# A change to a kernel

A Trainium2 kernel in raw Bass. Each change is traced through the code before it is run; then its result is given, and at the end why.

## The inputs

The reference program's inputs, by name, type and shape:

~~~text
L0_attn_x: float32 [2, 2048, 512]
L0_attn_norm_scale: float32 [512]
L0_attn_in_proj_w: float32 [512, 2312]
L0_attn_conv_weight: float32 [4, 1024]
L0_attn_conv_bias: float32 [1024]
L0_attn_A_log: float32 [8]
L0_attn_dt_bias: float32 [8]
L0_attn_D: float32 [1024]
L0_attn_out_proj_w: float32 [1024, 512]
L0_ffn_router_w: float32 [64, 512]
L0_ffn_router_bias: float32 [64]
L0_ffn_gate_w: float32 [64, 128, 512]
L0_ffn_up_w: float32 [64, 128, 512]
L0_ffn_down_w: float32 [64, 512, 128]
L0_ffn_sh_gate_w: float32 [2, 512, 512]
L0_ffn_sh_up_w: float32 [2, 512, 512]
L0_ffn_sh_down_w: float32 [2, 512, 512]
~~~

## The kernel

This version passes the check below. Parts that the changes do not touch are left out, as marked.

~~~python
from contextlib import ExitStack
import concourse.bass as bass
from concourse import mybir
ALU = mybir.AluOpType
ACT = mybir.ActivationFunctionType
F32 = mybir.dt.float32
F32R = mybir.dt.float32r
BF16 = mybir.dt.bfloat16
U32 = mybir.dt.uint32
AX_X = mybir.AxisListType.X
P = 128
BATCH, SEQ, D = 2, 2048, 512
T = BATCH * SEQ
# ... lines 14 to 16 left out
ROW = D + 2 * K + 1
R_WEIGHT, R_SLOT, R_TOKEN = D, D + K, D + 2 * K
FS = 1024
CF = FS // P
TILES = T // P
LN_EPS, RMS_EPS = 1e-5, 1e-6
BR = 512
NR = T // BR
TR = BR // P
BS = 256
NS = T // BS
TS = BS // P
UN = CF // 2
POS = 3 * UN
XB = 3
PIECE = 2048
SHW = 2 * KD * FS + CF * D
PIECES = SHW // PIECE
PAIRS = E // 2
# ... lines 36 to 42 stand in the diff
HR = 3
FROM_MEMORY = range(2, 12)
OWN = ["late_loaded", "x_stored", "added", "merged", "merged_near", "slots_cleared", "acc_cleared", "last_read"] + [
    f"rows_sent{u}" for u in range(HR)]
DI, NH, DS, CONV = 1024, 8, 128, 4
HP = DI // NH
CI = DI // P
BM = 256
NM = T // BM
TM = BM // P
XM = 3
LO_AT = 32
CR = LO_AT + NH
PROJ = 2 * DI + NH + 2 * DS
SPLIT_COL = NH + 6 * P
IN_WIDTHS = [NH] + [2 * P] * ((PROJ - NH) // (2 * P))
SHARED_AT = 2 * 4 * SHW
HS_AT = SHARED_AT + 8384
ROUTED_AT = HS_AT + 41792
LINE = 256
def is_(n, value):
    return isinstance(n, int) and n == value
def wait(engine, sem, value):
    if not is_(value, 0):
        engine.wait_ge(sem, value)
def wait_apart(c, ne, *waits):
    waits = [(sem, value if isinstance(value, int) else ne.to_reg(value)) for sem, value in waits if not is_(value, 0)]
    ne.wait_ge(c.built, c.BUILT)
    for sem, value in waits:
# ... lines 72 to 74 left out
class Region:
    def __init__(self, nc, tag, first):
        self.nc, self.tag, self.next = nc, tag, first
    def __call__(self, name, shape, dt=F32, like=None, past=0):
# ... lines 79 to 81 left out
        if like is not None:
            self.next += (like + past - self.next) % LINE
        at = self.next
        self.next += (size + 31) // 32 * 32
        return self.nc.alloc_sbuf_tensor_at(f"{self.tag}_{name}", shape, dt, offset=at)
# ... lines 87 to 98 left out
def make_constants(nc, c, pool):
    built = c.built
    g = nc.gpsimd
    g.memset(c.ones[:], 1.0).then_inc(built, 1)
# ... lines 103 to 107 left out
    g.memset(c.picks[:], 0.0).then_inc(built, 1)
# ... lines 109 to 113 left out
    g.affine_select(out=c.upto[:], in_=c.ones[:], compare_op=ALU.is_ge, fill=0.0, base=0,
                    pattern=[[1, P]], channel_multiplier=-1).then_inc(built, 1)
    g.affine_select(out=c.before[:], in_=c.ones[:], compare_op=ALU.is_ge, fill=0.0, base=-1,
# ... lines 117 to 119 left out
    g.affine_select(out=c.picks[:], in_=c.picks[:], compare_op=ALU.not_equal, fill=1.0, base=0,
# ... lines 121 to 124 left out
    g.affine_select(out=c.picks[:], in_=c.picks[:], compare_op=ALU.not_equal, fill=1.0, base=-LO_AT,
# ... lines 126 to 132 left out
    g.tensor_copy(c.ones_bf[:], c.ones[:]).then_inc(built, 1)
# ... lines 134 to 136 left out
def ffn(nc, tag, c, sems, src, acc, xg, turned, shw, routw, routb, ew, first_token, clear_slots, merge_all, prior=None):
# ... lines 138 to 146 left out
    with ExitStack() as ctx:
# ... lines 148 to 150 left out
        f.follow, f.sems = None, {}
        def sem(name):
            f.sems[name] = sems(name)
            return f.sems[name]
        sb = Region(nc, tag, c.first_byte)
        w_hi, w_lo = sb("w_hi", [P, SHW], F32R), sb("w_lo", [P, SHW], F32R)
        w_at, gap = c.first_byte, LINE - 64
        sb = Region(nc, tag, c.first_byte + SHARED_AT)
        hts_hi, hts_lo = [None, None], [None, None]
        hts_hi[0], hts_lo[0] = sb("hts_hi0", [P, KD, BS], F32R, w_at, gap), sb("hts_lo0", [P, KD, BS], F32R, w_at, gap)
        sb = Region(nc, tag, c.first_byte + HS_AT)
# ... lines 162 to 188 left out
        rows = [ex(f"rows{u}", [P, ROW]) for u in range(EU)]
# ... lines 190 to 222 left out
        rows_loaded, w_loaded = [sem(f"rows_loaded{u}") for u in range(EU)], [sem(f"w_loaded{u}") for u in range(EU)]
# ... lines 224 to 226 left out
        added, merged, merged_near, last_read = sem("added"), sem("merged"), sem("merged_near"), sem("last_read")
# ... lines 228 to 259 left out
        pair_added, block_added, n = {}, {}, 0
# ... lines 261 to 270 left out
        block_added[NS - 2] = ALL_ADDED + 32
        def sync(sp):
# ... lines 273 to 277 left out
            def load_pair(q):
                u = q % EU
                if q < EU:
                    for v in range(HR):
                        sp.wait_ge(rows_sent[v], 16 * TR * K * len(range(v, NR, HR)))
                    sp.wait_ge(routed, 1)
                    sp.wait_ge(acc_cleared, 16 * CLEARS)
                else:
                    sp.wait_ge(xt_full, q - EU + 1)
                    sp.wait_ge(weight_ready, q - EU + 1)
                sp.dma_start(rows[u][:], xg_q[q]).then_inc(rows_loaded[u], 16)
                if q >= EU:
                    sp.wait_ge(y_full, q - EU + 1)
                sp.dma_start(w[u][:], ew[q]).then_inc(w_loaded[u], 16)
# ... lines 292 to 298 left out
            def load_turned(b):
                for v in range(2):
                    sp.wait_ge(turned_stored[v], 32 * (KD // 2) * stored(b // 2))
                sp.wait_ge(up_full, (b - 1) * UN)
# ... lines 303 to 313 left out
            def load_router():
                sp.dma_start(r_raw, routw.rearrange("p (k e) -> p k e", k=KD)).then_inc(small_loaded, 16)
                sp.dma_start(rbias[:], routb.to_broadcast([P, E])).then_inc(small_loaded, 16)
# ... lines 317 to 331 left out
            def program():
# ... lines 333 to 345 left out
                for b in range(NS):
                    if b + 1 < NR:
# ... lines 348 to 351 left out
                    if b < NR:
                        store_turned(b, 0)
                    if 1 <= b <= NR + 1:
                        sp.wait_ge(acc_ready, b * TS)
                        sp.dma_start(acc_s[b - 1], xs[:, (b - 1) % XB, :, :]).then_inc(x_stored, 16)
                    if b < NR:
                        for k in range(1, KD):
                            store_turned(b, k)
# ... lines 360 to 379 stand in the diff
        def gpsimd(pool):
            g_ = nc.gpsimd
            def inv_std(r):
                for at, n in [(0, TS), (TS, TS)] if r == 0 else [(r * TR, TR)]:
                    pool.wait_ge(var_ready, norms(at))
                    g_.tensor_tensor(rstd[:, at:at + n], var_eps[:, at:at + n], c.neg_half[:, 0:n],
                                     ALU.pow).then_inc(rstd_ready, 1)
            def send_rows(r, first, count):
                if first == 0:
                    wait_apart(c, g_, (slots_cleared, 16 if clear_slots else 0), (slot_ready, r + 1))
                for at in range(first, first + count):
                    j = at // K
                    g_.indirect_dma_start(
                        out=xg, out_offset=bass.IndirectOffsetOnAxis(ap=slot_now[r % HR][:, at:at + 1], axis=0),
                        in_=hr[r % HR][:, j, :], in_offset=None, bounds_check=SLOTS - 1,
                        oob_is_err=False).then_inc(rows_sent[r % HR], 16)
            def clear_acc(i):
                first = (NR + 1) * BS
                n = (2 * HALF - first) // (CLEARS * P)
                at = first + i * n * P
                pool.dma_start(acc[at:at + n * P, :].rearrange("(p a) d -> p a d", p=P),
                               zeros[:, 0:D].unsqueeze(1).to_broadcast([P, n, D])).then_inc(acc_cleared, 16)
            def add_block(b, before):
                pool.wait_ge(acc_ready, (b + 1) * TS)
                if before:
                    pool.wait_ge(added, before)
                pool.dma_start(acc_s[b], xs[:, b % XB, :, :], accum_op=ALU.add).then_inc(added, 16)
            def add_pair(q, before):
                wait_apart(c, g_, (y_ready, q + 1), (row_no_ready, q + 1), (added, before))
                g_.indirect_dma_start(
                    out=acc, out_offset=bass.IndirectOffsetOnAxis(ap=row_no[:, q:q + 1], axis=0),
                    in_=y[q % EY][:], in_offset=None, bounds_check=2 * HALF - 1, oob_is_err=True,
                    compute_op=ALU.add).then_inc(added, 16)
            def merge(first, rows, done):
                pool.dma_start(acc[first:first + rows, :], acc[HALF + first:HALF + first + rows, :], accum_op=ALU.add,
                               max_dma_last_dim=8192).then_inc(done, 16)
            def early():
                inv_std(0)
            def program():
# ... lines 419 to 422 left out
                if clear_slots:
                    n = SLOTS // P
                    pool.wait_ge(w_lo_done, PIECES)
# ... lines 426 to 441 stand in the diff
                        clear_acc(b - 1)
                pool.wait_ge(acc_cleared, 16 * CLEARS)
                pool.wait_ge(x_stored, 16 * (NR + 1))
                before, freed = 0, None
                for g in range(NS * POS):
                    b, q = sends_block(g), begins(g)
                    if b is not None:
                        add_block(b, before)
                        before, freed = block_added[b], b + XB
# ... lines 451 to 457 left out
                pool.wait_ge(added, ALL_ADDED)
                if f.follow:
                    f.follow.pool.first()
                add_block(NS - 3, ALL_ADDED)
                pool.wait_ge(hs_mid, own(NS - 1) * TS)
                last = xs[:, (NS - 1) % XB, :, :]
# ... lines 464 to 472 stand in the diff
                    pool.wait_ge(merged_near, 16)
# ... lines 474 to 482 stand in the diff
        def scalar(act):
            a = nc.scalar
            def split(o):
# ... lines 486 to 489 left out
                a.activation(w_hi[:, i * PIECE:(i + 1) * PIECE], stage[slot_of[o]], ACT.Copy).then_inc(w_hi_done, 1)
            def normed(b):
# ... lines 492 to 499 left out
                for j in range(TS):
                    at = b * TS + j
                    a.activation(hs[:, j, :], rows_of[:, j, :], ACT.Identity,
                                 bias=neg_mean[:, at:at + 1]).then_inc(hs_mid, 1)
                for j in range(TS):
                    at = b * TS + j
                    act.wait_ge(hs_mid, own(b) * TS - TS + j + 1)
                    a.activation(hs[:, j, :], hs[:, j, :], ACT.Identity,
                                 scale=rstd[:, at:at + 1]).then_inc(hs_ready, 1)
            def turned_s(b, half):
                act.wait_ge(ts_full, 2 * own(b) - 1 + half)
                a.activation(hts_hi[b % 2][:, 2 * half:2 * half + 2, :], turned_in(b, half)[:, :, :], ACT.Copy).then_inc(hts_hi_ready, 1)
# ... lines 512 to 516 left out
            def product_hi(i):
# ... lines 518 to 520 left out
                a.activation(act_hi[:, i % 2, :, :], prod[:, i % 2, :, :], ACT.Copy).then_inc(act_hi_ready, 1)
            def turned_r(r, k):
# ... lines 523 to 528 left out
                a.activation(htr_hi[:, k % 2, :], p_x0[:], ACT.Copy).then_inc(htr_hi_ready, 1)
            def turn_logits(r):
# ... lines 531 to 534 left out
                a.activation(logit_t[:], p_x1[:], ACT.Copy).then_inc(logit_t_ready, 1)
# ... lines 536 to 538 left out
            def rows_out(q):
                act.wait_ge(xt_full, q + 1)
                a.activation(xt[:, q % 2, :, :], p_x0[:, :].rearrange("p (k t) -> p k t", k=KD), ACT.Copy).then_inc(xt_ready, 1)
# ... lines 542 to 546 left out
            def expert_out(q):
                act.wait_ge(y_full, q + 1)
                if q >= EY:
                    act.wait_ge(added, pair_added[q - EY])
                a.activation(y[q % EY][:], p_x2[:], ACT.Copy).then_inc(y_ready, 1)
# ... lines 552 to 571 left out
            def program():
# ... lines 573 to 581 left out
                a.activation(r_both[:, :, 0, :], r_view, ACT.Copy).then_inc(r_split, 1)
# ... lines 583 to 619 left out
        def tensor(pe):
# ... lines 621 to 653 left out
            def down(i):
                b, u = divmod(i, UN)
                pe.wait_ge(act_ready, i + 1)
                if b == 0 and u % 2 == 0:
                    pe.wait_ge(w_lo_done, order.index(UN + u // 2) + 1)
# ... lines 659 to 703 left out
            def turn_rows(q):
                pe.wait_ge(rows_loaded[q % EU], 16 * (q // EU + 1))
# ... lines 706 to 710 left out
            def expert_gate_up(q):
                pe.wait_ge(xt_ready, q + 1)
                pe.wait_ge(w_loaded[q % EU], 16 * (q // EU + 1))
# ... lines 714 to 797 left out
        def vector(dve):
            v = nc.vector
            steps = [0]
            def link(ins):
                steps[0] += 1
                ins.then_inc(dve_step, 1)
                dve.wait_ge(dve_step, steps[0])
# ... lines 805 to 828 left out
            def norm_apply(r):
# ... lines 830 to 832 left out
                for j in range(TR):
                    at = r * TR + j
# ... lines 835 to 879 left out
            def assign_weights(r):
# ... lines 881 to 886 left out
                v.tensor_tensor(hr[u][:, :, R_WEIGHT:R_WEIGHT + K], weight[:],
                                wsum[:].unsqueeze(2).to_broadcast([P, TR, K]), ALU.mult).then_inc(slot_ready, 1)
# ... lines 889 to 903 left out
            def finish(b):
                dve.wait_ge(down_done, (b + 1) * UN)
# ... lines 906 to 911 left out
            def know(q):
                u = q % EU
                token = rows[u][:, R_TOKEN:R_TOKEN + 1]
                dve.wait_ge(rows_loaded[u], 16 * (q // EU + 1))
# ... lines 916 to 955 left out
            def program():
# ... lines 957 to 969 left out
                for b in range(NS):
                    for u in range(UN):
                        i, g = b * UN + u, b * POS + 3 * u
                        routes, turns = b < NR, b + 1 < NS and b + 1 not in FROM_MEMORY
                        if routes and u == 0 and b > 0:
                            norm_apply(b)
                        if u == 0 and 1 <= b <= NR:
                            assign_slots(b - 1)
                        if u == 1 and 1 <= b <= NR:
                            assign_weights(b - 1)
                            if b == NR:
# ... lines 981 to 1001 left out
                        if b + 1 < NR and u == 1:
# ... lines 1003 to 1010 left out
                        if f.follow and b == NS - 1:
                            f.follow.dve.early(u)
                finish(NS - 1)
# ... lines 1014 to 1016 left out
        f.sp, f.pool, f.act, f.pe, f.dve = (
            sync(nc.sync), gpsimd(nc.gpsimd), scalar(nc.scalar), tensor(nc.tensor), vector(nc.vector))
        f.up_full, f.down_done, f.acc_ready, f.added, f.ts_full, f.act_hi_ready, f.y_full = (
            up_full, down_done, acc_ready, added, ts_full, act_hi_ready, y_full)
        f.TURNED = 2 * own(NS - 1)
        f.BEFORE_LAST_ADDED, f.ALL_ADDED = block_added[NS - 2], ALL_ADDED
        return f
def mamba(nc, c, s, src, dst, ins, prior):
# ... lines 1025 to 1033 left out
    SLOT_OF = [0, 1, 2, 3, 0, 1, 2, 3, 2, 0, 1, 0, 1, 0]
# ... lines 1035 to 1039 left out
    J_DT, J_C, J_B, J_TOK, J_CUM = 0, 1, 2, 3, 6
# ... lines 1041 to 1043 left out
    RING = [job for job in range(JOBS) if job not in IN_X + IN_Y]
    with ExitStack() as ctx:
        def ps(name, shape, dt=F32):
            return ctx.enter_context(nc.psum_tensor(f"m_{name}", shape, dt))
        def sem(name):
            return s(f"m_{name}")
        sb = Region(nc, "m", c.first_byte + ROUTED_AT)
        w_at, gap = c.first_byte, LINE - 64
        wi_a = (sb("wi_a_hi", [P, KD, SPLIT_COL - NH], F32R, w_at), sb("wi_a_lo", [P, KD, SPLIT_COL - NH], F32R, w_at))
        w_dt = sb("w_dt", [P, KD, CR], F32R)
        h, bt = sb("h", [P, TM, D]), sb("bt", [P, BM])
        ht_hi, ht_lo = sb("ht_hi", [P, KD, BM], F32R, w_at, gap), sb("ht_lo", [P, KD, BM], F32R, w_at, gap)
        sb.next += (w_at - sb.next) % LINE
        both, x = Region(nc, "m", sb.next), [None] * XM
        stage = [sb("stage0", [P, KD * 2 * P]), sb("stage1", [P, KD * 2 * P])]
        y_hi, y_lo = [both("y_hi0", [P, CI, P], F32R)], [both("y_lo0", [P, CI, P], F32R)]
        nscale, convw, convb, dskip = sb("nscale", [P, KD]), sb("convw", [P, CI, CONV]), sb("convb", [P, CI]), sb("dskip", [P, CI])
        dtb, a_neg = sb("dtb", [P, NH]), sb("a_neg", [P, NH])
# ... lines 1062 to 1080 stand in the diff
        wi_b_hi = sb("wi_b_hi", [P, B_PIECES, KD, 2 * P], F32R)
        wo_hi = sb("wo_hi", [P, CI, D], F32R)
        both = Region(nc, "m", sb.next)
        gate = sb("gate", [P, CI, BM])
# ... lines 1085 to 1088 left out
        xt = sb("xt", [P, CI, BM])
        sb = Region(nc, "m", c.first_byte + SHARED_AT)
        both = Region(nc, "m", sb.next)
        ssm = sb("ssm", [P, CI, HALO + BM])
        stage += [both("stage2", [P, KD * 2 * P]), both("stage3", [P, KD * 2 * P])]
        sb = Region(nc, "m", c.first_byte + HS_AT)
        x[2], x[1] = sb("x2", [P, TM, D]), sb("x1", [P, TM, D])
        cdec_both = sb("cdec", [P, TM, NH, P])
        decay_both = sb("decay", [P, TM, NH, P])
        cdec, decay = [cdec_both[:, j, :, :] for j in range(TM)], [decay_both[:, j, :, :] for j in range(TM)]
# ... lines 1099 to 1104 stand in the diff
            if first < SPLIT_COL:
                return [part[:, :, first - NH:first - NH + n] for part in wi_a]
            i, at = divmod(first - SPLIT_COL, 2 * P)
            return [part[:, i, :, at:at + n] for part in wi_b]
        p_x, p_y, p_cr, p_ab = (ps(name, [P, 2, 512]) for name in ("p_x", "p_y", "p_cr", "p_ab"))
# ... lines 1110 to 1115 left out
        wide = lambda t: t[:, :, :].rearrange("p b (h q) -> p (b h) q", q=BM)
        HH = NH // 2
# ... lines 1118 to 1121 left out
        x_loaded, x_stored = [sem(f"x_loaded{u}") for u in range(XM)], [sem(f"x_stored{u}") for u in range(XM)]
        x_added, odd_loaded = [sem(f"x_added{u}") for u in range(XM)], sem("odd_loaded")
        var_ready, inv_ready, h_ready = sem("var_ready"), sem("inv_ready"), sem("h_ready")
# ... lines 1125 to 1131 stand in the diff
        cr_full, cdec_exp, cdec_ready = sem("cr_full"), sem("cdec_exp"), sem("cdec_ready")
        diff_ready, decay_exp, decay_ready = sem("diff_ready"), sem("decay_exp"), sem("decay_ready")
        tap_ready, conv_ready, halo_ready, xt_ready, gate_ready = (
# ... lines 1135 to 1141 left out
        def piece(i):
            at = stage[SLOT_OF[i]]
            if i < IN_PIECES:
                first, n = sum(IN_WIDTHS[:i]), IN_WIDTHS[i]
                hi, lo = wi(first, n)
                return ins["winp"][:, KD * first:KD * (first + n)], KD * n, [
                    (at[:, k * n:(k + 1) * n], hi[:, k, :], lo[:, k, :], nscale[:, k:k + 1]) for k in range(KD)]
            cols = slice((i - IN_PIECES) * OUTC, (i - IN_PIECES + 1) * OUTC)
            return ins["wout"][:, cols], OUTC, [(at[:, 0:OUTC], flat(wo_hi)[:, cols], flat(wo_lo)[:, cols], None)]
# ... lines 1151 to 1153 left out
        def sync(sp):
            def load_piece(i):
                if i == 2:
                    sp.wait_ge(prior.up_full, (NS - 1) * UN)
# ... lines 1158 to 1161 left out
            def early():
# ... lines 1163 to 1166 left out
                sp.dma_start(dtb[:], ins["dtb"].to_broadcast([P, NH])).then_inc(small_loaded, 16)
                sp.dma_start(a_neg[:], ins["alog"].to_broadcast([P, NH])).then_inc(small_loaded, 16)
                for i in range(STAGES):
                    load_piece(i)
                sp.wait_ge(prior.added, prior.ALL_ADDED)
# ... lines 1172 to 1175 left out
            def program():
# ... lines 1177 to 1179 left out
                sp.wait_ge(prior.added, prior.BEFORE_LAST_ADDED)
                for n in range(NM):
# ... lines 1182 to 1187 left out
                    if n == NM - 2:
                        sp.wait_ge(cleared, CLEARED)
                        phase.follow.sp.early()
# ... lines 1191 to 1195 left out
        def gpsimd(pool):
# ... lines 1197 to 1213 left out
            def block_(n):
                def decay_state(j):
                    pool.wait_ge(etot_ready, n * TM + j + 1)
                    pool.wait_ge(state_ready, n * TM + j + 1)
                    g.tensor_tensor(state_dec[:], state[:], etot[:, j, :].unsqueeze(2).to_broadcast([P, NH, HP]),
                                    ALU.mult).then_inc(state_dec_ready, 1)
                def decay_inputs(j):
# ... lines 1221 to 1223 left out
                    g.tensor_tensor(xs[:], xdt[j][:], to_end[:, j, :].unsqueeze(2).to_broadcast([P, NH, HP]),
                                    ALU.mult).then_inc(xs_ready, 1)
                decay_state(0)
                for i in range(2):
                    pool.wait_ge(cdec_exp, n * 2 + i + 1)
                    part = cdec_both[:, :, i * HH:(i + 1) * HH, :]
                    g.tensor_tensor(part, part, ct[:, :].rearrange("p (j t) -> p j t", j=TM).unsqueeze(2).to_broadcast(
# ... lines 1231 to 1233 left out
                if not is_(n, NM - 1):
                    inv_std(n + 1)
                else:
                    phase.follow.pool.early()
                decay_inputs(0)
                if not is_(n, NM - 1):
# ... lines 1240 to 1255 left out
        def scalar(act):
            a = nc.scalar
            def split(i):
                act.wait_ge(piece_loaded[SLOT_OF[i]], 16 * uses(i))
                for at, hi, _, scale in piece(i)[2]:
                    ins_ = a.activation(hi, at, ACT.Identity if scale is not None else ACT.Copy,
                                        **({"scale": scale} if scale is not None else {}))
                ins_.then_inc(w_hi_done, 1)
            def turned(n):
                for r in range(2):
                    act.wait_ge(t_full, n * 2 + r + 1)
                    a.activation(ht_hi[:, 2 * r:2 * r + 2, :], p_cr[:, r, :].rearrange("p (k t) -> p k t", k=2),
                                 ACT.Copy).then_inc(ht_hi_ready, 1)
            def copy_job(n, job, out, rows=P):
                act.wait_ge(ab_full, n * JOBS + job + 1)
                cols = out.free_size()
                part = ab_of(job)[0:rows, 0:cols]
                a.activation(out, part if len(out.shape) == 2 else part.rearrange("p (j q) -> p j q", j=out.shape[1]),
# ... lines 1274 to 1280 stand in the diff
            def tokens_out(n):
                wait(act, s_full, n * TM)
                copy_job(n, J_TOK, tok[:, :])
            def softplus(n):
                act.wait_ge(nabs_ready, n + 1)
                a.activation(nabs[:], nabs[:], ACT.Exp).then_inc(soft_exp, 1)
                act.wait_ge(soft_exp, n + 1)
                a.activation(nabs[:], nabs[:], ACT.Ln, bias=c.ones[:, 0:1]).then_inc(soft_ready, 1)
            def block_(n):
                def ssm_job(m):
# ... lines 1291 to 1294 left out
                    a.activation(xt[:, m, :], ab_of(J_SSM[m])[:, 0:BM], ACT.Identity,
                                 bias=convb[:, m:m + 1], scale=convw[:, m, HALO:CONV]).then_inc(tap_ready, 1)
                    a.activation(ssm[:, m, HALO:], ab_of(J_SSM[m])[:, 0:BM], ACT.Copy).then_inc(ab_free, 1)
                    if is_(n, 0) and UPFRONT + m < N_PIECES:
# ... lines 1299 to 1304 left out
                a.activation(cum_t[:], ab_of(J_CUM)[0:NH, BM:2 * BM], ACT.Copy).then_inc(cum_t_ready, 1)
                copy_job(n, J_CUM, cum[:, :, :, :].rearrange("p a j h -> p (a j h)"))
                act.wait_ge(cum_t_ready, n + 1)
                wait(act, cr_full, n * TM)
                a.activation(cum_rows[0:NH, :], cum_t[:], ACT.Copy).then_inc(cum_hi_ready, 1)
# ... lines 1310 to 1315 left out
                def carried(i):
                    wait_apart(c, a, (cr_full, n * 2 + i + 1), (y_full, n * TM))
                    for j in range(TM):
                        bias = {"bias": c.cut[:, n:n + 1]} if j == 0 else {}
                        ins_ = a.activation(cdec[j][:, i * HH:(i + 1) * HH, :], wide(p_cr)[:, :, j * P:(j + 1) * P],
# ... lines 1321 to 1330 left out
                def gate_job(m):
                    if m == 0:
                        wait(act, out_full, n * TM)
                    copy_job(n, J_GATE[m], gate[:, m, :])
# ... lines 1335 to 1351 left out
                if is_(n, NM - 1):
                    act.wait_ge(cleared, CLEARED)
                    phase.follow.act.early(0)
                act.wait_ge(ab_free, n * JOBS + J_GATE[7] + 1)
                a.activation(gate[:], gate[:], ACT.Silu).then_inc(gate_ready, 1)
                if not is_(n, NM - 1):
                    turned(n + 1)
                    head(n + 1)
                else:
                    phase.follow.act.early(1)
                for j in range(TM):
# ... lines 1363 to 1368 left out
                    a.activation(y_hi[j][:], xt[:, :, j * P:(j + 1) * P], ACT.Copy).then_inc(y_hi_ready, 1)
                    if more:
                        softplus(n + 1)
                if is_(n, NM - 1):
                    phase.follow.act.early(2)
            def early(u):
                if u == 0:
                    act.wait_ge(small_loaded, 96)
                    a.activation(a_neg[:], a_neg[:], ACT.Exp).then_inc(a_exp, 1)
                    a.activation(w_dt[:, :, NH:LO_AT], c.ones[:, 0:LO_AT - NH].unsqueeze(1).to_broadcast([P, KD, LO_AT - NH]),
                                 ACT.Copy, scale=0.0).then_inc(gap_set, 1)
# ... lines 1380 to 1389 left out
                    split(6)
                    split(7)
                if u == 3:
# ... lines 1393 to 1401 stand in the diff
                head(0)
                tokens_out(0)
                softplus(0)
                act.wait_ge(prior.down_done, NS * UN)
                act.wait_ge(prior.added, prior.BEFORE_LAST_ADDED)
# ... lines 1407 to 1411 left out
        def tensor(pe):
# ... lines 1413 to 1417 left out
            def turn(n):
                pe.wait_ge(h_ready, n * TM + TM)
                wait(pe, diff_ready, n * (TM * NH))
                for k in range(KD):
                    for j in range(TM):
                        mm = t.matmul(p_cr[:, k // 2, (k % 2) * BM + j * P:(k % 2) * BM + (j + 1) * P],
# ... lines 1424 to 1427 left out
            def ab(n, job):
# ... lines 1429 to 1432 left out
                else:
                    at = RING.index(job)
                    before = n * JOBS + RING[at - 2] - (JOBS if at < 2 else 0)
# ... lines 1436 to 1438 left out
            def project_dt(n):
                if is_(n, 0):
                    pe.wait_ge(w_lo_done, 1)
                    pe.wait_ge(gap_set, 1)
                out = ab(n, J_DT)[0:CR, 0:BM]
# ... lines 1444 to 1448 left out
            def project(n, job, col):
                if is_(n, 0):
                    pe.wait_ge(w_lo_done, (col - NH) // (2 * P) + 2)
                out = ab(n, job)[:, 0:BM]
# ... lines 1453 to 1456 left out
                mm.then_inc(ab_full, 1)
            def to_tokens(n):
                pe.wait_ge(ab_free, n * JOBS + J_B + 1)
# ... lines 1460 to 1466 stand in the diff
                mm.then_inc(ab_full, 1)
            def cumulate(n):
                pe.wait_ge(la_ready, n + 1)
# ... lines 1470 to 1478 stand in the diff
                    pe.wait_ge(prior.acc_ready, NS * TS)
                wait(pe, y_read, n * TM)
                for j in range(TM):
# ... lines 1482 to 1484 left out
            def spread(n, i):
                if i == 0:
                    pe.wait_ge(state_ready, n * TM + 1)
                    pe.wait_ge(pick_ready, 1)
                    pe.wait_ge(cum_lo_ready, n + 1)
                else:
# ... lines 1491 to 1497 stand in the diff
                pe.wait_ge(xt_ready, n * 2 + 2)
                if j == 0:
                    wait(pe, out_ready, n * TM)
# ... lines 1501 to 1509 left out
            def y_product(n, j):
# ... lines 1511 to 1518 left out
                for hd in range(NH):
                    out = heads(p_y)[:, hd, :]
                    t.matmul(out, xdt[j][:, hd, :], decay[j][:, hd, :], start=True, stop=False)
                    mm = t.matmul(out, state[:, hd, :], cdec[j][:, hd, :], start=False, stop=True)
                mm.then_inc(y_full, 1)
            def state_product(n, j):
                pe.wait_ge(xs_ready, n * TM + j + 1)
                if is_(n, NM - 1) and j == 0:
# ... lines 1527 to 1531 left out
                for b in range(2):
                    mm = t.matmul(p_cr[:, b, :], btok[:, j, :],
# ... lines 1534 to 1536 left out
            def out_product(n, j):
                pe.wait_ge(y_ready, n * TM + j + 1)
                if is_(n, 0):
# ... lines 1540 to 1551 left out
            def block_(n):
# ... lines 1553 to 1558 left out
                if not is_(n, 0):
# ... lines 1560 to 1570 left out
                if not is_(n, NM - 1):
# ... lines 1572 to 1575 left out
                if not is_(n, NM - 1):
# ... lines 1577 to 1580 left out
                else:
                    pe.wait_ge(cleared, CLEARED)
                    phase.follow.pe.early(0)
                    y_product(n, 1)
                    phase.follow.pe.early(1)
# ... lines 1586 to 1598 left out
        def vector(dve):
            v = nc.vector
            steps = [0]
            def link(ins):
                steps[0] += 1
                ins.then_inc(dve_step, 1)
                dve.wait_ge(dve_step, steps[0])
# ... lines 1606 to 1651 left out
            def time_steps(n):
# ... lines 1653 to 1655 left out
                v.scalar_tensor_tensor(nabs[:], dtv[:], -1.0, dtv[:], ALU.mult, ALU.min).then_inc(nabs_ready, 1)
# ... lines 1657 to 1670 left out
            def mask_cb(n):
                dve.wait_ge(cb_full, n + 1)
                v.tensor_tensor(cb[:], p_y[:, 0, 0:TM * P].rearrange("p (j t) -> p j t", j=TM),
                                c.upto[:].unsqueeze(1).to_broadcast([P, TM, P]), ALU.mult).then_inc(cb_ready, 1)
            def differences(n, i):
                dve.wait_ge(cdec_exp, n * 2 + i + 1)
                dve.wait_ge(y_full, n * TM)
                for at in range(HH):
                    hd = i * HH + at
                    for j in range(TM):
                        v.tensor_scalar(decay[j][:, hd, :], wide(p_cr)[:, at, j * P:(j + 1) * P], cum[:, 0, j, hd:hd + 1],
                                        0.0, ALU.subtract, ALU.min).then_inc(diff_ready, 1)
            def by_cb(n, j):
                dve.wait_ge(cb_ready, n + 1)
                dve.wait_ge(decay_exp, n * 2 + 2)
                v.tensor_tensor(decay[j][:], decay[j][:], cb[:, j, :].unsqueeze(1).to_broadcast([P, NH, P]),
                                ALU.mult).then_inc(decay_ready, 1)
            def convolve(n, m):
                dve.wait_ge(ab_free, n * JOBS + J_SSM[m] + 1)
                for i in range(HALO):
                    ins_ = v.scalar_tensor_tensor(xt[:, m, :], ssm[:, m, i:i + BM], convw[:, m, i:i + 1],
                                                  xt[:, m, :], ALU.mult, ALU.add)
                    if i < HALO - 1:
                        link(ins_)
                ins_.then_inc(conv_ready, 1)
                if is_(n, 0) and UPFRONT + m < N_PIECES:
                    split(UPFRONT + m)
            def times_dt(n, j):
                dve.wait_ge(xtr_full, n * TM + j + 1)
                if is_(n, 0):
# ... lines 1701 to 1704 left out
                for part in parts:
                    ins_ = v.tensor_tensor(xdt[j][:, part, :], heads(p_x)[:, part, :],
                                           dt[:, j, part].unsqueeze(2).to_broadcast([P, NH // len(parts), HP]), ALU.mult)
# ... lines 1708 to 1726 left out
            def add_state(n, j):
                dve.wait_ge(s_full, n * TM + j + 1)
                dve.wait_ge(state_dec_ready, n * TM + j + 1)
                v.tensor_tensor(state[:], state_dec[:], heads(p_cr), ALU.add).then_inc(state_ready, 1)
# ... lines 1731 to 1754 left out
            def program():
                dve.wait_ge(prior.down_done, NS * UN)
                dve.wait_ge(prior.act_hi_ready, NS * UN)
# ... lines 1758 to 1763 stand in the diff
                    more = n + 1 < NM
                    if n > 0:
                        add_out(n - 1, 0)
# ... lines 1767 to 1783 left out
                    if more:
                        dve.wait_ge(conv_ready, n * CI + CI)
                        v.tensor_scalar(ssm[:, :, 0:HALO], ssm[:, :, BM:BM + HALO], c.keep[:, n + 1:n + 2], None,
                                        ALU.mult).then_inc(halo_ready, 1)
                        norm_apply(n + 1)
                    else:
                        dve.wait_ge(cleared, CLEARED)
                        phase.follow.dve.early(0)
# ... lines 1792 to 1803 left out
                    else:
                        add_state(n, 0)
                        phase.follow.dve.early(1)
# ... lines 1807 to 1816 left out
                    else:
                        phase.follow.dve.early(2)
# ... lines 1819 to 1823 left out
        phase.sp, phase.pool, phase.act, phase.pe, phase.dve = (
            sync(nc.sync), gpsimd(nc.gpsimd), scalar(nc.scalar), tensor(nc.tensor), vector(nc.vector))
# ... lines 1826 to 1830 left out
def build(nc, ins, out):
    with ExitStack() as ctx:
        def sb(name, shape, dt=F32):
            return ctx.enter_context(nc.sbuf_tensor(name, shape, dt))
        c = Names()
        c.ones, c.ident, c.upto = sb("ones", [P, P]), sb("ident", [P, P]), sb("upto", [P, P])
        c.before, c.ones_bf = sb("before", [P, P], BF16), sb("ones_bf", [P, P], BF16)
# ... lines 1838 to 1841 left out
        c.picks = sb("picks", [P, NH])
        c.first_byte = (nc.sbuf_base + 31) // 32 * 32
        after_ffn = nc.dram_tensor("after_ffn", (2 * HALF, D), F32).ap()
        after_mamba = nc.dram_tensor("after_mamba", (T, D), F32).ap()
        turned = nc.dram_tensor("turned_rows", (NS, P, 2, KD * BS), F32).ap()
# ... lines 1847 to 1850 left out
        with Phase(nc) as s:
# ... lines 1852 to 1854 left out
            second = state_space.follow = ffn(nc, "b", c, lambda name: own.get(name, first.sems[name]), after_mamba, out,
# ... lines 1856 to 1912 left out
def kernel(**inputs):
# ... lines 1914 to 1918 left out
    ins = {name[3:]: nc.dram_tensor(name, a.shape, mybir.dt.from_np(a.dtype), kind="ExternalInput").ap()
# ... lines 1920 to 1924 left out
~~~

## The check

Each version is built for the chip and then run in the instruction-level simulator with its race detector on. The run must end, and the outputs must be finite and agree with the reference within bounds. A version can fail by a data race, a semaphore race, a deadlock, NaN or inf, wrong values, a read of memory that it has not written, or a refusal by the build. The simulator fills memory that was never written with NaN and refuses most reads of bytes that still belong to an earlier tile. The race detector takes semaphore waits and drains, with what follows from them, as order. Queue order serves between TensorE's matmuls and transposes, except in the row-tile case below; on another engine it does not order a compute instruction's write after an earlier compute instruction's read, whatever the distance. It also counts as data races, when nothing orders them, two engines on one PSUM bank and 32-partition quadrant, reads included; two matmuls from different row tiles of one tiling mode into one bank and quadrant; and two Pool instructions in which different Q7 cores both read or both write the same 16 partitions, the cores being counted from each operand's start partition. A wait on an engine's compute instruction covers its earlier compute instructions. Most reads of SBUF or PSUM bytes last written under another tensor's name are refused, padding included.

## Change 1, to the kernel above

~~~diff
--- before.py
+++ after.py
@@ -36,7 +36,7 @@
 EU = 3
 EY = 5
 EW = KD * 2 * F + D
-PAIR_UNIT = (NR + 1) * UN + 3
+PAIR_UNIT = (NR + 1) * UN + 2
 LATE = NR + 1 + XB
 HALF = T + P
 CLEARS = 6
@@ -360,20 +360,23 @@
                     if b + 1 in FROM_MEMORY:
                         load_turned(b + 1)
                     for g in range(b * POS, (b + 1) * POS):
+                        if g == (NR + 1) * POS:
+                            for q in range(EU):
+                                load_pair(q)
                         q = begins(g)
                         if q and q - 1 + EU < PAIRS:
                             load_pair(q - 1 + EU)
                         if g == b * POS + 6 and b + 2 < LATE:
                             load_xs(b + 2)
-                        if g == b * POS + 6 and b == NR + 1:
-                            for q in range(EU):
-                                load_pair(q)
                 if f.follow:
                     f.follow.sp.early()
                 for j in range(TS):
                     sp.wait_ge(acc_ready, (NS - 1) * TS + j + 1)
                     sp.dma_start(acc_s[NS - 1][:, j, :], xs[:, (NS - 1) % XB, j, :]).then_inc(x_stored, 16)
                 sp.wait_ge(x_stored, 16 * (NR + 1 + TS))
+                if not f.follow:
+                    sp.wait_ge(added, block_added[NS - 2])
+                    sp.wait_ge(merged, 16 * (NR - 1))
             part = Names()
             part.early, part.program = early, program
             return part
@@ -426,16 +429,17 @@
                     pool.dma_start(xg.rearrange("(p a) d -> p (a d)", p=P).rearrange("p (n m) -> p n m", n=n),
                                    zeros[:, :].unsqueeze(1).to_broadcast([P, n, ROW])).then_inc(slots_cleared, 16)
                 inv_std(1)
-                for b in range(1, NR + 2):
+                for b in range(1, NR + 1):
+                    each = 4 if b == NR else 2
                     for u in range(UN):
                         for half, full in enumerate((gate_full, up_full)):
                             n = 2 * u + half
                             if u < UN // 2 and 2 <= b:
                                 pool.wait_ge(full, b * UN + u + 1)
                                 send_rows(b - 2, TR * K // 2 + 2 * n, 2)
-                            if u >= UN // 2 and b <= NR:
+                            if u >= UN // 2:
                                 pool.wait_ge(full, b * UN + u + 1)
-                                send_rows(b - 1, 2 * (n - UN), 2)
+                                send_rows(b - 1, each * (n - UN), each)
                         if u == UN // 2 - 1 and b + 1 < NR:
                             inv_std(b + 1)
                     if b <= CLEARS:
@@ -464,9 +468,11 @@
                 pool.dma_start(last, acc_s[NS - 1], accum_op=ALU.add).then_inc(last_read, 16)
                 if merge_all:
                     merge((NS - 2) * BS, BS, merged_near)
+                    for i in range(2):
+                        merge(i * BR, BR, merged)
                     pool.wait_ge(last_read, 16)
                     pool.dma_start(last, odd_s[NS - 1], accum_op=ALU.add).then_inc(last_read, 16)
-                    for i in range(NR - 2):
+                    for i in range(2, NR - 2):
                         merge(i * BR, BR, merged)
                     pool.wait_ge(added, block_added[NS - 3])
                     merge((NR - 2) * BR, BR, merged)
@@ -474,9 +480,7 @@
                 add_block(NS - 2, ALL_ADDED)
                 if f.follow:
                     f.follow.pool.early()
-                pool.wait_ge(added, block_added[NS - 2])
-                if merge_all:
-                    pool.wait_ge(merged, 16 * (NR - 1))
+                    pool.wait_ge(added, block_added[NS - 2])
             part = Names()
             part.early, part.program = early, program
             return part
@@ -1062,19 +1066,19 @@
         assert sb.next <= prior.pairs_end
         x[0], ct = sb("x0", [P, TM, D]), sb("ct", [P, BM])
         early = sb.next
-        dtt = sb("dtt", [CR, BM])
+        dtt = sb("dtt", [P, BM])
         cum_t = Region(nc, "m", early)("cum_t", [NH, BM])
         tok = sb("tok", [P, TM * P + TM * NH])
         btok = tok[:, 0:TM * P].rearrange("p (j n) -> p j n", j=TM)
         dtraw = tok[:, TM * P:]
-        dtv, nabs, dt, la = sb("dtv", [P, TM, NH]), sb("nabs", [P, TM, NH]), sb("dt", [P, TM, NH]), sb("la", [P, TM, NH])
+        dtv, nabs, dt = sb("dtv", [P, TM, NH]), sb("nabs", [P, TM, NH]), sb("dt", [P, TM, NH])
         stats, mv = sb("stats", [P, TM, 6]), sb("mv", [P, TM, 2])
         var2, inv2 = sb("var2", [P, 2, TM]), sb("inv2", [P, 2, TM])
         one_inv, mean_inv = sb("one_inv", [P, TM]), sb("mean_inv", [P, TM])
-        cum_rows = sb("cum_rows", [CR, BM], F32R)
+        cum_rows = sb("cum_rows", [P, BM], F32R)
         cb = sb("cb", [P, TM, P])
         cum = sb("cum", [P, 2, TM, NH])
-        pick = sb("pick", [CR, NH], F32R)
+        pick = sb("pick", [P, NH], F32R)
         to_end, etot = sb("to_end", [P, TM, NH]), sb("etot", [P, TM, NH])
         state_dec = sb("state_dec", [P, NH, HP])
         sb = Region(nc, "m", c.first_byte)
@@ -1099,6 +1103,9 @@
         xdt_both = sb("xdt", [P, TM, NH, HP])
         xdt = [xdt_both[:, j, :, :] for j in range(TM)]
         xs, state = sb("xs", [P, NH, HP]), sb("state", [P, NH, HP])
+        la_wide = sb("la", [P, (TM - 1) * NH + P])
+        la = la_wide[:, 0:TM * NH].rearrange("p (j h) -> p j h", j=TM)
+        assert sb.next <= c.first_byte + ROUTED_AT
         def wi(first, n):
             if first == DT0:
                 return w_dt[:, :, 0:NH], w_dt[:, :, LO_AT:CR]
@@ -1125,7 +1132,7 @@
         t_full, ht_hi_ready, ht_ready = sem("t_full"), sem("ht_hi_ready"), sem("ht_ready")
         ab_full, ab_free, cb_full, cb_ready = sem("ab_full"), sem("ab_free"), sem("cb_full"), sem("cb_ready")
         nabs_ready, soft_ready, la_ready = sem("nabs_ready"), sem("soft_ready"), sem("la_ready")
-        soft_exp = sem("soft_exp")
+        soft_exp, dtt_set = sem("soft_exp"), sem("dtt_set")
         pick_ready, cum_t_ready, cum_hi_ready, cum_lo_ready = (
             sem("pick_ready"), sem("cum_t_ready"), sem("cum_hi_ready"), sem("cum_lo_ready"))
         to_end_ready, ends_ready, etot_ready = sem("to_end_ready"), sem("ends_ready"), sem("etot_ready")
@@ -1274,7 +1281,9 @@
                              ACT.Copy).then_inc(ab_free, 1)
             def head(n):
                 wait(act, cum_lo_ready, n)
-                copy_job(n, J_DT, dtt[:, :], CR)
+                if is_(n, 0):
+                    act.wait_ge(dtt_set, 1)
+                copy_job(n, J_DT, dtt[0:CR, :], CR)
                 wait(act, cdec_ready, n * TM)
                 copy_job(n, J_C, ct[:, :])
                 copy_job(n, J_B, bt[:, :])
@@ -1393,9 +1402,10 @@
                     turned(0)
                     freed(2)
                     split(8)
-                    a.activation(cum_rows[:].rearrange("p (j t) -> p j t", j=TM),
-                                 c.ones[0:CR, :].unsqueeze(1).to_broadcast([CR, TM, P]), ACT.Copy, scale=0.0)
-                    a.activation(pick[:], c.picks[0:CR, :], ACT.Copy).then_inc(pick_ready, 1)
+                    ones2 = c.ones[:, :].unsqueeze(1).to_broadcast([P, TM, P])
+                    a.activation(dtt[:].rearrange("p (j t) -> p j t", j=TM), ones2, ACT.Copy, scale=0.0).then_inc(dtt_set, 1)
+                    a.activation(cum_rows[:].rearrange("p (j t) -> p j t", j=TM), ones2, ACT.Copy, scale=0.0)
+                    a.activation(pick[:], c.picks[:, :], ACT.Copy).then_inc(pick_ready, 1)
             def freed(u):
                 act.wait_ge(prior.up_full, (NS - 1) * UN + u + 1)
             def program():
@@ -1460,7 +1470,7 @@
                 out = ab(n, J_TOK)
                 for j in range(TM):
                     at = TM * P + j * NH
-                    t.matmul(out[:, at:at + NH], dtt[:, j * P:(j + 1) * P], c.picks[0:CR, :], start=True, stop=True)
+                    t.matmul(out[:, at:at + NH], dtt[:, j * P:(j + 1) * P], c.picks[:, :], start=True, stop=True)
                 for j in range(TM):
                     mm = t.matmul(out[:, j * P:(j + 1) * P], bt[:, j * P:(j + 1) * P], c.ident[:],
                                   is_transpose=True, start=True, stop=True)
@@ -1470,9 +1480,10 @@
                 out = ab(n, J_CUM)
                 for i, m in enumerate((c.upto, c.ones)):
                     t.matmul(out[:, i * TM * NH:(i + 1) * TM * NH], m[:],
-                             la[:, :, :].rearrange("p j h -> p (j h)"), start=True, stop=True)
+                             la_wide[:, 0:TM * NH], start=True, stop=True)
                 for j in range(TM):
-                    mm = t.matmul(out[0:NH, BM + j * P:BM + (j + 1) * P], la[:, j, :], c.upto[:], start=True, stop=True)
+                    mm = t.matmul(out[:, BM + j * P:BM + (j + 1) * P], la_wide[:, j * NH:j * NH + P], c.upto[:],
+                                  start=True, stop=True)
                 mm.then_inc(ab_full, 1)
             def b_by_c(n):
                 if n == 0:
@@ -1491,7 +1502,7 @@
                     pe.wait_ge(diff_ready, (n * 2 + i) * NH)
                 for at in range(HH):
                     hd = i * HH + at
-                    mm = t.matmul(wide(p_cr)[:, at, :], pick[:, hd:hd + 1].to_broadcast([CR, P]),
+                    mm = t.matmul(wide(p_cr)[:, at, :], pick[:, hd:hd + 1].to_broadcast([P, P]),
                                   cum_rows[:, :], start=True, stop=True)
                 mm.then_inc(cr_full, 1)
             def x_to_tokens(n, j):
@@ -1758,6 +1769,7 @@
                 dve.wait_ge(w_lo_done, UPFRONT)
                 v.memset(state[:], 0.0).then_inc(state_ready, 1)
                 v.memset(ssm[:, :, 0:HALO], 0.0).then_inc(halo_ready, 1)
+                link(v.memset(la_wide[:, TM * NH:], 0.0))
                 time_steps(0)
                 decay_steps(0)
                 for n in range(NM):
~~~

### Trace

1. The hunks, in order.
 - `PAIR_UNIT` goes from 39 to 38.
 - SP issues the first `EU` `load_pair` calls at g == 108 instead of 114, and the phase with no follower gets final waits on `added` and `merged`.
 - The Pool row-sending loop loses b = 9; b = 8 sends 4 slots at a time.
 - Two merges move ahead of the `last_read` wait.
 - The final Pool waits shrink to one, only with a follower.
 - `dtt`, `cum_rows` and `pick` widen to P partitions.
 - `la` leaves the small region and becomes the front of `la_wide` in the HS region.
 - Semaphore `dtt_set` is new, with an ACT increment and an ACT wait.
 - ACT zeroes all of `dtt` and `cum_rows`.
 - The matmuls of `to_tokens`, `cumulate` and `spread` use 128 rows or columns.
 - DVE gains a linked memset of the `la_wide` tail.

2. Row sends. T = 4096 and NR = 8. The old code sent 2*(n-4) for n = 4..7, slots 0..7, then `TR * K // 2 + 2 * n`. The old halves meet if TR*K = 16, so K = 4. At b = 1, n = 4..7 send slots 0..7 of r = 0. At b = 2, n = 0..3 send 8..15 of r = 0 and n = 4..7 start r = 1. At b = 8, n = 0..3 finish r = 6, and `each` = 4 sends 0..3, 4..7, 8..11, 12..15 of r = 7. Totals per ring stay 16*16*len(range(v, 8, 3)), which is what `load_pair` waits for. The `first == 0` call still waits `slot_ready` 8, made by `assign_weights(7)` at b = 8, u = 1, while these sends follow unit 2. `clear_acc` needs b = 1..6 only, so nothing is lost.

3. Could the earlier pair loads hang? At b = 9, SP has stored block 8 and issued `load_turned(10)` before g = 108. `load_pair(0)` waits for rows (last gate `up_full` 36), `routed` 1 and `acc_cleared` 96. Pool reaches all its sends and clears without anything SP issues after g = 108. `x_stored` 144 counts the stores for b = 1..9, already issued. `load_xs(11)` stands behind, at 114, and is not needed before block 11. No cycle appears.

4. Does unit 38 pair with the SP positions? Unit 38 is position 114 at three positions per unit. If `begins(114)` gives 0, `if q and` skips it, and the three first loads were issued at 108. The body of `begins` and the pair spacing are left out. The later loads keep their `xt_full`, `weight_ready` and `y_full` waits, so the shift moves all of them together. `load_turned(11)` at 120 still has a block of slack before block 11.

5. Are the pair buffers free that early? Formerly the row-send chain implied `up_full` 38; now it implies 36. The explicit waits on `rows_sent`, `routed` and `acc_cleared` remain. The layout behind `ex` is left out, so an alias relying on the two extra units cannot be excluded; no printed line shows one.

6. Merges. Merges 0 and 1 touch rows 0..1023 and their copies at HALF. Pool has passed `pool.wait_ge(added, ALL_ADDED)` and `x_stored` 144, so the pair additions and the first stores have landed. `add_block(13)`, the block 15 reads and the near merge of block 14 lie elsewhere in DRAM. The Trainium skill's DMA page says accumulates on the same bytes must be separated by the earlier DMA's full completion; these bytes are disjoint. `merged` counts 2 + 4 + 1 = 7, matching 16*(NR-1) = 112. No intermediate value is waited on.

7. Does removing Pool's last waits leave a DMA unfinished? Without a follower, SP waits `added` to `block_added[NS-2]` and `merged` to 112. Pool still waits `merged_near`. With a follower, Pool keeps the `added` wait. It drops the `merged` wait, which matters only if the first phase has `merge_all`; that call is left out, though `odd_loaded` in mamba suggests unmerged halves. The last waits simply move to another queue.

8. Space for `la_wide`. In the HS region: x2 and x1 8192, cdec 8192, decay 8192, xdt 8192, xs 4096, state 4096, total 40960. `la_wide` is (8+128)*4 = 544, giving 41504. ROUTED_AT - HS_AT is 41792, so 288 bytes remain and the new assert holds. Widening `dtt`, `cum_rows` and `pick` costs no bytes, since a partition's share depends on the free size.

9. Who writes `la_wide` before PE reads it? The slices are columns 0..127 for j = 0 and 8..135 for j = 1, with 136 allocated. `decay_steps` writes 0..15 through the `la` view, same name; the memset writes 16..135 and is linked. `la_ready` is a later DVE increment, so the PE wait covers it. Output rows 0..7 have the same products as before; extra rows are finite and `cum_t` reads `[0:NH]`. The output stays in columns 256..511 of one 2 KiB bank. Earlier tenants at offset 40960 are left out; the neighbouring `state` memset sits at the same point in DVE's program, after `down_done`.

10. `dtt` rows 40..127. ACT writes zeros over all rows in early(3), and `head(0)` waits `dtt_set` 1 before writing `dtt[0:CR, :]`. `cum_t` shares the bytes but only on partitions 0..7, which each `head` overwrites as `dtt` before `to_tokens`. Reads of 0..127 therefore find the name `dtt`. Could the earlier write hit the prior phase's bytes? `freed(2)` precedes it, as it preceded the `cum_rows` write in the same area; the prior layout is not printed. The 64-byte shift after `la` leaves raises the same unseen question.

11. `spread` contracts 128 rows. `cum_rows` is hi in 0..7, lo from 32, zeros elsewhere; `c.picks` is memset over all P rows, with ones only at p = h and p = 32 + h. Zero times zero adds nothing. `pick_ready` follows both ACT writes. All operands start at partition 0, and K = 128 is legal.

12. Weighing. The riskiest new access is PE's 128-column read of `la_wide`, closed by `link(v.memset(la_wide[:, TM * NH:], 0.0))` and `la_ready`. What remains are aliases with the neighbouring phases, for `dtt`, `la_wide` and the early pair buffers; a race there would be the likeliest failure. The forecast is a pass.

Verdict before the run: it passes the check (chance of passing: 70 in 100).

### Result

The version passed the check. It also gave the right result on a Trainium2 chip.

## Why change 1 passed

A near version failed with a data race:

~~~text
RaceCondition: Single-core race (core 0)
WRITE(m_dtt_135) without proper synchronization with prior op WRITE(m_dtt_135) which is Activation instruction #356, but this WRITE is only synchronized with Activation instructions through #351.
Prior Instruction I-3987 : ACT Activation out=[dt.float32@m_dtt_135_set:[[256, 128], [1, 256]]] in=[dt.float32@ones_set:[[128, 128], [0, 2], [1, 128]], 0, 0, 0] func=ActivationFunctionType.Copy 
Current Instruction I-3991 : ACT Activation wait:S[m_ab_full]>=1 out=[dt.float32@m_dtt_135_set:[[256, 40], [1, 256]]] in=[dt.float32@m_p_ab_set:[[1024, 40], [1, 256]], 0, 1, 0] func=ActivationFunctionType.Copy  update:S[m_ab_free]++1
~~~

From that version to this one (the hunks that bear on the fault; 8 others are left out):

~~~diff
--- before.py
+++ after.py
@@ -1129,5 +1133,5 @@
         ab_full, ab_free, cb_full, cb_ready = sem("ab_full"), sem("ab_free"), sem("cb_full"), sem("cb_ready")
         nabs_ready, soft_ready, la_ready = sem("nabs_ready"), sem("soft_ready"), sem("la_ready")
-        soft_exp = sem("soft_exp")
+        soft_exp, dtt_set = sem("soft_exp"), sem("dtt_set")
         pick_ready, cum_t_ready, cum_hi_ready, cum_lo_ready = (
             sem("pick_ready"), sem("cum_t_ready"), sem("cum_hi_ready"), sem("cum_lo_ready"))
@@ -1278,4 +1282,6 @@
             def head(n):
                 wait(act, cum_lo_ready, n)
+                if is_(n, 0):
+                    act.wait_ge(dtt_set, 1)
                 copy_job(n, J_DT, dtt[0:CR, :], CR)
                 wait(act, cdec_ready, n * TM)
@@ -1397,7 +1403,7 @@
                     freed(2)
                     split(8)
-                    for rows in (dtt, cum_rows):
-                        a.activation(rows[:].rearrange("p (j t) -> p j t", j=TM),
-                                     c.ones[:, :].unsqueeze(1).to_broadcast([P, TM, P]), ACT.Copy, scale=0.0)
+                    ones2 = c.ones[:, :].unsqueeze(1).to_broadcast([P, TM, P])
+                    a.activation(dtt[:].rearrange("p (j t) -> p j t", j=TM), ones2, ACT.Copy, scale=0.0).then_inc(dtt_set, 1)
+                    a.activation(cum_rows[:].rearrange("p (j t) -> p j t", j=TM), ones2, ACT.Copy, scale=0.0)
                     a.activation(pick[:], c.picks[:, :], ACT.Copy).then_inc(pick_ready, 1)
             def freed(u):
~~~

The easiest place to break is the pair of ScalarE writes to `dtt`. In `early(3)`, `a.activation(dtt[:]...scale=0.0)` now clears all 128 partitions. `head(0)` then has `copy_job(n, J_DT, dtt[0:CR, :], CR)` write the first 40 from PSUM. The clear feeds the 128-row contraction in `to_tokens`, so both writes are needed, in that order.

The near version has both writes and no wait between them that covers the clear. Its message names exactly this pair. I-3987 writes `[256, 128]` of `m_dtt_135`, and I-3991 writes `[256, 40]`. I-3991 waits only for `m_ab_full` >= 1, which covers Activation instructions through #351, while the clear is #356.

The passing version adds `.then_inc(dtt_set, 1)` to the clear and `act.wait_ge(dtt_set, 1)` under `is_(n, 0)`. Later blocks need no such wait, since the clear happens once.

The deciding rule is the checker's: queue position on ScalarE did not order these two overlapping writes, and a semaphore wait does. It comes from the message. The Trainium skill calls the ScalarE queue strict FIFO. The near version on a chip: not run.

`la_wide` is covered separately: the linked memset fills columns 16 to 135, `la` holds 0 to 15, and `la_ready` follows.

The trace in hindsight. The forecast was right. Step 10 decided the tested point: it quotes the `dtt_set` wait before the write of `dtt[0:CR, :]`, but treats it mainly as initialisation and does not ask whether ScalarE could overlap its own two writes. Step 12 ranked the `la_wide` read above it, while the near run shows `dtt` was the pair needing a new wait.

Steps 4, 5, 7, 9 and 10 rested partly on left-out lines: `begins`, the `ex` layout, the `ffn` calls with `merge_all`, and the prior tenants of the `dtt` and `la_wide` bytes. The pass settles these for the simulator, and the chip run gave the right result.

To carry over. When a padding clear is widened over a buffer that the same ScalarE queue later writes in part, look for a semaphore wait that covers the clear itself; the later write's wait on TensorE's output may cover only older ScalarE instructions.
